# A change to a kernel

A Trainium2 kernel in raw Bass. Each change is traced through the code before it is run; then its result is given, and at the end why.

## The inputs

From the reference program:

~~~python
kernel_name = 'mk_gnn_preln_d1_gnn_r32_a49891'
_drawn_inputs = setup_inputs
def setup_inputs(seed: int=0):
    np.random.seed(seed)
    _w = jnp.asarray
    def _rec_inputs():
        import jax
        import jax.numpy as jnp
        _gk = jax.random.key(seed)
        x = -0.0006008 + 1.001 * jax.random.normal(jax.random.fold_in(_gk, 1), (3125, 256), jnp.float32)
        src = jax.random.randint(jax.random.fold_in(_gk, 2), (50000,), 0, 3125, jnp.int32)
        dst = jnp.minimum((3125 * jax.random.uniform(jax.random.fold_in(_gk, 3), (50000,)) ** 2.0).astype(jnp.int32), 99999)
        _o = jnp.argsort(dst, stable=True)
        src = src[_o]
        dst = dst[_o]
        return (x, src, dst)
    x, src, dst = _rec_inputs()
    def _L0_gnn_setup():
        import jax, jax.numpy as jnp
        import numpy as np
        N_NODES = 10000
        N_EDGES = 10000
        IN_CH = 256
        LATENT = 128
        OUT_CH = 256
        def _glorot(key, fan_in, fan_out):
            s = jnp.sqrt(2.0 / (fan_in + fan_out)).astype(jnp.float32)
            return jax.random.normal(key, (fan_in, fan_out), dtype=jnp.float32) * s
        def _sage_conv(x, src, dst, Wl, Wr, b):
            n = x.shape[0]
            agg = jax.ops.segment_sum(x[src], dst, num_segments=n)
            deg = jax.ops.segment_sum(jnp.ones_like(dst, dtype=x.dtype), dst, num_segments=n)
            mean = agg / jnp.maximum(deg, 1.0)[:, None]
            return mean @ Wl + x @ Wr + b
        key = jax.random.key(seed)
        ks = jax.random.split(key, 16)
        x = jax.random.normal(ks[0], (N_NODES, IN_CH), dtype=jnp.float32)
        edge_index = jax.random.randint(ks[1], (2, N_EDGES), 0, N_NODES, dtype=jnp.int64)
        dims = [(IN_CH, 2 * LATENT), (2 * LATENT, LATENT), (LATENT, 2 * LATENT), (2 * LATENT, OUT_CH)]
        params = {}
        for i, (fi, fo) in enumerate(dims, start=1):
            params[f'Wl{i}'] = _glorot(ks[2 + 3 * (i - 1)], fi, fo)
            params[f'Wr{i}'] = _glorot(ks[3 + 3 * (i - 1)], fi, fo)
            params[f'b{i}'] = jnp.zeros((fo,), dtype=jnp.float32)
        return {'x': x, 'edge_index': edge_index, **params}
    _L0_gnn_all = _L0_gnn_setup()
    _L0_gnn_in = {k: v for k, v in _L0_gnn_all.items() if k in ('Wl1', 'Wr1', 'b1', 'Wl2', 'Wr2', 'b2', 'Wl3', 'Wr3', 'b3', 'Wl4', 'Wr4', 'b4')}
    del _L0_gnn_all
    return {'x': x, 'src': src, 'dst': dst, 'L0_gnn_Wl1': _L0_gnn_in['Wl1'], 'L0_gnn_Wr1': _L0_gnn_in['Wr1'], 'L0_gnn_b1': _L0_gnn_in['b1'], 'L0_gnn_Wl2': _L0_gnn_in['Wl2'], 'L0_gnn_Wr2': _L0_gnn_in['Wr2'], 'L0_gnn_b2': _L0_gnn_in['b2'], 'L0_gnn_Wl3': _L0_gnn_in['Wl3'], 'L0_gnn_Wr3': _L0_gnn_in['Wr3'], 'L0_gnn_b3': _L0_gnn_in['b3'], 'L0_gnn_Wl4': _L0_gnn_in['Wl4'], 'L0_gnn_Wr4': _L0_gnn_in['Wr4'], 'L0_gnn_b4': _L0_gnn_in['b4']}
def setup_inputs(seed=0):
    import zlib
    import numpy as np
    out = dict(_drawn_inputs(seed))
    spreads = {'L0_gnn_b1': (0.0, 0.1),
     'L0_gnn_b2': (0.0, 0.1),
     'L0_gnn_b3': (0.0, 0.1),
     'L0_gnn_b4': (0.0, 0.1)}
    factors = {}
    for name, (base, spread) in spreads.items():
        noise = np.random.default_rng([zlib.crc32(name.encode()), seed]).standard_normal(out[name].shape)
        drawn = base * np.exp(spread * noise) if base else spread * noise
        out[name] = jnp.asarray(drawn.astype(out[name].dtype))
    for name, factor in factors.items():
        out[name] = (out[name] * factor).astype(out[name].dtype)
    return out
~~~

## The kernel

This version passes the check below. Parts that the changes do not touch are left out, as marked.

~~~python
import concourse.bass as bass
from concourse import mybir
from contextlib import ExitStack, contextmanager
class Order:
    def __init__(self, engine, semaphore):
        self.engine, self.semaphore, self.count, self.before = engine, semaphore, 0, 0
    def after(self, instruction):
        instruction.then_inc(self.semaphore, 1)
        self.count += 1
        self.engine.wait_ge(self.semaphore, self.before + self.count)
    @contextmanager
    def rounds(self, done_rounds, per_round, n_rounds):
        start = self.count
        self.before, self.count = done_rounds * per_round + start, 0
        yield
        assert self.count == per_round, (self.count, per_round)
        self.before, self.count = 0, start + per_round * n_rounds
def sage_stack_kernel(nc, x, src, dst, Wl1, Wr1, b1, Wl2, Wr2, b2, Wl3, Wr3, b3, Wl4, Wr4, b4, out):
# ... lines 19 to 162 left out
    def script(q):
        steps = [("step", (w, i)) for w in FILLS[q] for i in range(steps_of([w]))]
        work = []
        for k in range(NT):
            work += [("sum", k)]
            if q == 1 and k in FIRST_LIN_K:
                work += [("lin", 4 * FIRST_LIN_K.index(k) + j) for j in range(4)]
# ... lines 170 to 200 left out
    with ctx:
# ... lines 202 to 360 left out
        lin_ps = pb("lin_ps", [P, 2, 512], f32)
# ... lines 362 to 366 left out
        dve_order = sem("dve_order")
# ... lines 368 to 384 left out
        step_tables = sem("step_tables")
# ... lines 386 to 409 left out
        root_made = sem("root_made")
        shift_made = sem("shift_made")
        h0_made = sem("h0_made")
        h0_high = sem("h0_high")
        h0_low = sem("h0_low")
        h0_turned = sem("h0_turned")
        h0T_copied = sem("h0T_copied")
        hot_made = sem("hot_made")
        hot_used = sem("hot_used")
        window_stored = sem("window_stored")
        batch_made = sem("batch_made")
        batch_used = sem("batch_used")
        heavy_key_made = sem("heavy_key_made")
        heavy_counted = sem("heavy_counted")
        heavy_stored = sem("heavy_stored")
        degree_done = sem("degree_done")
        degree_inverted = sem("degree_inverted")
        degree_turned = sem("degree_turned")
        wr2_loaded = sem("wr2_loaded")
        late_loaded = sem("late_loaded")
        rdeg_made = sem("rdeg_made")
        rdeg_stored = sem("rdeg_stored")
        h0T_stored = [sem(f"h0T_stored_{i}") for i in range(NCH)]
        hT_stored = [None] + [sem(f"hT{i}_stored") for i in range(1, 4)]
        L = range(5)
        self_loaded = [sem(f"self_loaded_{i}") for i in L]
        rdeg_loaded = [sem(f"rdeg_loaded_{i}") for i in L]
        agg_done = [sem(f"agg_done_{i}") for i in L]
        agg_scaled = [sem(f"agg_scaled_{i}") for i in L]
        lin_done = [sem(f"lin_done_{i}") for i in L]
        relu_done = [sem(f"relu_done_{i}") for i in L]
        high_done = [sem(f"high_done_{i}") for i in L]
        low_done = [sem(f"low_done_{i}") for i in L]
        turned = [sem(f"turned_{i}") for i in L]
        turn_copied = [sem(f"turn_copied_{i}") for i in L]
        H_stored = sem("H_stored")
        narrow_done = sem("narrow_done")
        summed = sem("summed")
        H_loaded = [sem(f"H_loaded_{i}") for i in range(NCH - 1)]
        x4_loaded = sem("x4_loaded")
        x4_biased = sem("x4_biased")
        out_made = sem("out_made")
        out_stored = sem("out_stored")
        AGG = [0, 2, 1, 1, 2]
        SELF = [0, 2, 2, 1, 2]
        NEW = [0, 2, 1, 2, 2]
        TURNS = [0, 1, 1, 2, 0]
        LIN = [0, 2, 1, 2, 2]
        NW = 12
        CONSTS_RANK = 8
        CONSTS_FIRST = CONSTS_RANK + 3 + sum(r[4] == 0 for r in RUNS)
        CONSTS_NEXT = CONSTS_FIRST + sum(r[4] == 1 for r in RUNS)
        CONSTS_TURN = CONSTS_NEXT + 1
        CONSTS = CONSTS_TURN + 9
        LATE_KEYS = sum(r[4] > 1 for r in RUNS)
        LATE_CONSTS = len(FOURS) + 1
        LATE = 16 * 5
        x4 = newH[:, :, :, :].rearrange("p t h f -> p (t h f)").bitcast(f32).rearrange("p (t f) -> p t f", t=TPC)
        FULL = (CH, TPC)
        LAST = (TAIL, 1)
        def newH_flat(width):
            return newH[:, :, :, :].rearrange("p t h f -> p (t h f)")[:, 0:TPC * width].rearrange(
                "p (t w) -> p t w", t=TPC)
        def chunk_at(q):
            return ORDER[q] if isinstance(q, int) else q * -1 + NFULL
        def size_of(c):
            return LAST if isinstance(c, int) and c == NFULL else FULL
        def both(q, full, last):
            return full * q - (full - last if not isinstance(q, int) or q > 1 else 0)
        FIRST_BANK = [0, 0, 1, 0, 1]
        def over_places(eng, do, first):
            do(1, 1 - first)
            do(2, first)
            with eng.Fori(1, NCH // 2) as i:
                do(2 * i + 1, 1 - first)
                do(2 * i + 2, first)
        def chunk_cols(c, n):
            return bass.ds(c * CH, n)
        REST_AT = {1: (2, 6, 11), 2: (2, 10), 3: (2, 6, 9)}
        DEGREE_TURN_K, DEGREE_COPY_K = 12, 13
# ... lines 490 to 496 stand in the diff
        H0_LATE_K = (1, 4, 7, 10)
        RANK_K = 2
        CUT_K, CUT_SUM_K, TAKE_K, INVERT_K = 1, 4, 7, (9, 11, 13, 16)
        cuts = [partsT[:, :, :].rearrange("p a b -> p (a b)"),
                newH[:, 0:TPC // 2, :, :].rearrange("p t h f -> p (t h f)")]
        def cuts_of(part):
            first, n, slot, at, wide = part
            return cuts[slot][:, at:at + n * (wide + 1)].rearrange("p (s d) -> p s d", d=wide + 1)
        def wait_h0T(eng, *places):
            for j in places or range(NCH):
                eng.wait_ge(h0T_stored[j], 16)
        def h0_ps(j):
            if j < 3:
                return lin_ps[:, 0, :], lin_ps[:, 1, :]
            return (degree_ps, turn_bank) if j % 2 else (window_ps[:, 0, :], window_ps[:, 1, :])
        def square_ps(i):
            return (turn_bank, lin_ps[:, 0, :], lin_ps[:, 1, :])[i]
        def table_ps(turn, n):
            banks = ((agg_ps[:, 0, :], agg_ps[:, 1, :]), (lin_ps[:, 0, :], lin_ps[:, 1, :]), (degree_ps, turn_bank),
                     (degree_ps, turn_bank), (degree_ps, turn_bank))[turn]
            return [bank[:, 0:n] for bank in banks]
        EDGE_DMAS = 1 + (RFULL > RWIDE) + RP - RFULL
        def load_rows(eng, rows_, edges, loaded, pads):
            eng.dma_start(rows_[0:RWIDE, :], bass.AP(edges.tensor, 0, [[REACH, RWIDE], [1, RLEN]])).then_inc(loaded, 16)
            eng.wait_ge(pads_set, pads)
            if RFULL > RWIDE:
                eng.dma_start(rows_[RWIDE:RFULL, :],
                              bass.AP(edges.tensor, REACH * RWIDE, [[REACH, RFULL - RWIDE], [1, RLEN]])
                              ).then_inc(loaded, 16)
            for at in range(RFULL, RP):
                eng.dma_start(rows_[at:at + 1, 0:E - at * REACH],
                              edges[at * REACH:E].rearrange("(p e) -> p e", p=1)).then_inc(loaded, 16)
        block = ctx.enter_context(nc.Block())
        @block.sync
        def _(sp):
            load_rows(sp, dst_rows, dst, dst_loaded, 1)
            def load_x(c):
                n, t = size_of(c)
                if n == CH:
                    sp.dma_start(x_in[c], x_chunk(c)).then_inc(x_loaded[c], 16)
                else:
                    sp.wait_ge(tail_cleared, 1)
                    for at in (0, TWIN):
                        sp.dma_start(x_in[c][at:at + n, 0, :], x[c * CH:N, :]).then_inc(x_loaded[c], 16)
            def x_chunk(c):
                return x[chunk_cols(c, CH), :].rearrange("(t p) f -> p t f", p=P)
            def store_h0T(j):
                c = ORDER[j]
                n, t = size_of(c)
                sp.wait_ge(h0T_copied, 2 * (j + 1))
                sp.dma_start(hT_d[0][:, :, chunk_cols(c, n)], x_T[c][:, :, 0:n]).then_inc(h0T_stored[j], 16)
            for c in ORDER:
                load_x(c)
            nw = 0
            def small(dst_ap, src_ap, scattered=False):
                nonlocal nw
                nw += 1
                sp.dma_start(dst_ap, src_ap, allow_slow_non_contiguous=scattered).then_inc(weights_loaded, 16)
            for i, w in enumerate((Wl1, Wr1)):
                small(W14[:, i, :, :], w.rearrange("(k p) n -> p k n", p=P))
            for i, w in enumerate((Wl2, Wr2)):
                small((Wl2_sb[:, :, :], Wr2s)[i], w.rearrange("(k p) n -> p k n", p=P))
            for i, w in enumerate((Wl3, Wr3)):
                small(W3s[i], w)
            small(bT[:, 0:2], b1.rearrange("(k p) -> p k", p=P), True)
            small(bT[:, 2:3], b2.rearrange("(k p) -> p k", p=P), True)
            small(bT[:, 3:5], b3.rearrange("(k p) -> p k", p=P), True)
            for i, b in enumerate((b1, b2, b3)):
                small(bias_rows[i][:, 0:b.shape[0]],
                      b.rearrange("(o n) -> o n", o=1).broadcast_to([P, b.shape[0]]))
            assert nw == NW
            for l in (1, 2, 3, 4):
                def load_self(q, l=l):
                    c = chunk_at(q)
                    n, t = size_of(c)
                    if l == 1 and isinstance(q, int) and q <= 2:
                        wait_h0T(sp, *((q,) if q < 2 else ()))
                    sp.dma_start(selfT[:, 0:SELF[l], 0:n], hT_d[l - 1][:, 0:SELF[l], chunk_cols(c, n)]
                                 ).then_inc(self_loaded[l], 16)
                def double_tail(q):
# ... lines 577 to 684 left out
                if l == 1:
                    for q in range(2, NCH - 2):
                        after(q)
                    sp.wait_ge(degree_inverted, BY_STEPS)
# ... lines 689 to 802 left out
        def _(dve):
# ... lines 804 to 897 left out
            def step_keys(turn, piece, win_key, key, tile):
# ... lines 899 to 903 left out
                v.tensor_tensor(step_key[:, a:b, :], twice(key[:, 0:n], n), twice(tile[:, 0:n], n), ALU.add
                                ).then_inc(step_tables, 1)
            def early_tables(piece):
# ... lines 907 to 914 left out
                dve.wait_ge(step_tables, piece + 1)
            def edge_tables():
# ... lines 917 to 919 left out
                v.scalar_tensor_tensor(out=edge_key[:, 0:TUSED], in0=table_ps(2, TUSED)[1], scalar=float(NT),
                                       in1=tile_i[:, 0:TUSED], op0=ALU.mult, op1=ALU.add).then_inc(step_tables, 1)
                dve.wait_ge(step_tables, 3)
            def late_tables(piece):
                a, b = PIECES[piece]
                if piece == 3:
                    dve.wait_ge(step_sources, 1)
                    dve.wait_ge(step_tables, 4)
# ... lines 928 to 1046 left out
            def heavy_of(q):
# ... lines 1048 to 1072 left out
                def note(c, w):
                    dve.wait_ge(rdeg_cleared, ORDER.index(c) + 1 - BY_STEPS)
# ... lines 1075 to 1079 left out
                for c in DUE[q]:
                    if ORDER.index(c) < BY_STEPS:
# ... lines 1082 to 1142 left out
            def degrees(q):
# ... lines 1144 to 1148 left out
                v.reciprocal(rdeg_columns[0:rows_, q, 0:t], rdeg_columns[0:rows_, q, 0:t]).then_inc(degree_inverted, 1)
# ... lines 1150 to 1172 left out
            for q in range(NCH):
                for kind, k in script(q):
# ... lines 1175 to 1188 left out
                    if q >= BY_STEPS and k in INVERT_K:
                        invert_degrees(q, INVERT_K.index(k))
# ... lines 1191 to 1196 left out
                if q == 1:
                    load_heavy(dve, regs, 1)
                    dve.wait_ge(step_tables, 5)
# ... lines 1200 to 1241 left out
        def _(act):
# ... lines 1243 to 1250 left out
            def h0_root(j):
                c = ORDER[j]
                n, t = size_of(c)
                act.wait_ge(moments_made, BEFORE[j + 1])
                a.activation(rstd[:, c, 0:t], moments[c][:, 0:t, 1], ACT.Sqrt, bias=eps[:, 0:1],
                             scale=H0_SCALE ** -2).then_inc(root_made, 1)
            def h0_relu(j, tiles):
                c = ORDER[j]
                n, t = size_of(c)
                act.wait_ge(shift_made, j + 1)
                for i in tiles:
                    if i < t:
                        a.activation(x_in[c][:, i, :], x_in[c][:, i, :], ACT.Relu, bias=shift[:, c, i:i + 1],
                                     scale=rstd[:, c, i:i + 1]).then_inc(h0_made, 1)
            def h0_high_part(j):
                c = ORDER[j]
                n, t = size_of(c)
                act.wait_ge(h0_made, BEFORE[j + 1])
                a.activation(H[:, c * TPC:c * TPC + t, 0, :], x_in[c][:, 0:t, :], ACT.Copy).then_inc(h0_high, 1)
            def h0_copy(j):
                c = ORDER[j]
                n, t = size_of(c)
                act.wait_ge(h0_turned, 2 * j + 2)
                act.wait_ge(h0_low, j + 1)
                for f in range(2):
                    a.activation(x_T[c][:, f, 0:t * P], h0_ps(j)[f][:, 0:t * P], ACT.Copy, scale=1 / H0_SCALE
                                 ).then_inc(h0T_copied, 1)
# ... lines 1278 to 1281 left out
                    ins = a.activation(into[j], square_ps(i)[:, j * width:(j + 1) * width], ACT.Sqrt)
                ins.then_inc(norms_made, 1)
            def root_row(i):
                act.wait_ge(rows_summed, i + 1)
                a.activation(rownorm[:, 2 * i + 1:2 * i + 2], rownorm[:, 2 * i:2 * i + 1], ACT.Sqrt
                             ).then_inc(rows_rooted, 1)
            def step(w, i):
                if i < steps_of([w]) - 1:
                    return
                act.wait_ge(hot_used, HOT_AT[w] + steps_of([w]))
                a.activation(counts[:, :, 2 * w * WIN:2 * (w + 1) * WIN].rearrange("p t (a w) -> p a t w", a=2),
                             window_ps[:, FILL_AT[w] % 2, 0:2 * KEYS].rearrange("p (a w t) -> p a t w", a=2, w=WIN),
                             ACT.Copy).then_inc(window_stored, 1)
            regs = heavy_registers(act, "act")
            done_heavy = act.alloc_register("act_heavy")
            act.reg_mov(done_heavy, 0)
            def heavy_of(q):
                def store(w, first, n):
                    act.wait_ge(heavy_counted, act.snap(done_heavy, min_val=0, max_val=NWIN) + 1)
                    a.activation(counts[:, :, bass.ds(w * WIN, WIN)],
                                 window_ps[:, 0, 0:KEYS].rearrange("p (w t) -> p t w", w=WIN),
                                 ACT.Copy).then_inc(heavy_stored, 1)
                    act.reg_add(done_heavy, done_heavy, 1)
                for c in DUE.get(q, []):
                    heavy_windows(act, c, regs, store)
            def copy_degrees(q):
                n, t = size_of(chunk_at(q))
                act.wait_ge(degree_turned, q + 1)
                if q > 0:
                    act.wait_ge(agg_scaled[1], 2 * q)
                a.activation(rdeg[:, 0:n], degree_ps[:, 0:n], ACT.Copy).then_inc(rdeg_made, 1)
            def relu(l, q):
                n, t = size_of(chunk_at(q))
                bias = {1: 0, 2: 2, 3: 3}[l]
                if not isinstance(q, int) or q > 0:
                    act.wait_ge(hT_stored[l], 16 * q)
                    act.wait_ge(low_done[l], TURNS[l] * q)
                elif l > 1:
                    act.wait_ge(hT_stored[l - 1], 16 * NCH)
                for h in range(NEW[l]):
                    if l == 2:
                        act.wait_ge(summed, q + 1)
                        source = newT[:, 1, 0:n]
                    else:
                        act.wait_ge(lin_done[l], NEW[l] * q + h + 1)
                        source = lin_ps[:, h, 0:n]
                    a.activation(newT[:, h, 0:n], source, ACT.Relu, bias=bT[:, bias + h:bias + h + 1]
                                 ).then_inc(relu_done[l], 1)
            def high_part(l, q, h):
                n, t = size_of(chunk_at(q))
                if l == 1 and q == 0:
                    act.wait_ge(scales_made, 1)
                if l == 1:
                    act.wait_ge(narrow_done, q + 1)
                    if q + 1 >= BY_STEPS and q + 1 < NCH:
                        act.wait_ge(cuts_summed, q + 2 - BY_STEPS)
                else:
                    act.wait_ge(relu_done[l], NEW[l] * q + h + 1)
                if not (isinstance(q, int) and q == 0 and h == 0):
                    act.wait_ge(turned[l], TURNS[l] * q + h)
                a.activation(partsT[:, 0, 0:n], (lin_ps if l == 1 else newT)[:, h, 0:n], ACT.Copy,
                             scale=scale[:, l - 1:l]).then_inc(high_done[l], 1)
            def whole_sources(turn, n, into):
                act.wait_ge(steps_turned, turn + 1)
                if turn == 4:
                    act.wait_ge(step_tables, 4)
                a.activation(into[:, 0:n], table_ps(turn, n)[0], ACT.Copy, bias=float(SRC_MID)
                             ).then_inc(src_whole, 1)
            def spread_sources(piece):
                p0, p1 = PIECES[piece]
                act.wait_ge(within_cut, piece + 2)
                a.activation(step_src[:, p0:p1, :], within_late[:, 0:p1 - p0].unsqueeze(2).broadcast_to(
                    [P, p1 - p0, 2]), ACT.Copy).then_inc(step_sources, 1)
            def first_rows(part, cols, ps):
                act.wait_ge(rank_summed, part)
                a.activation(lo[:, cols], ps, ACT.Relu, bias=below_ones[:, 0:1]).then_inc(lo_made, 1)
            first_rows(1, slice(CUT, BOUNDS), degree_ps[:, 0:BOUNDS - CUT])
            first_rows(2, slice(MID, CUT), turn_bank[:, 0:CUT - MID])
            h0_root(0)
            between = {1: lambda: h0_relu(0, (0, 1)), 2: lambda: h0_relu(0, (2, 3)), 3: lambda: h0_high_part(0),
# ... lines 1362 to 1368 stand in the diff
                    between[i]()
            load_heavy(act, regs, 0)
            heavy_of(-1)
            act.wait_ge(step_tables, 3)
            def h0_whole(j):
                h0_relu(j, range(TPC))
                h0_high_part(j)
            def late_sources(piece):
                p0, p1 = PIECES[piece]
                whole_sources(piece + 1, p1 - p0, whole_late)
# ... lines 1379 to 1390 stand in the diff
                            11: lambda: h0_copy(6), 14: lambda: high_part(1, 0, 0), 23: lambda: copy_degrees(1)}
            for q in range(NCH):
                if q == 2:
                    load_heavy(act, regs, 1)
                    wait_h0T(act)
                for kind, k in script(q):
                    if kind == "step":
                        step(*k)
                    if kind != "sum":
                        continue
                    if q == 0 and k in first_round:
                        first_round[k]()
                    if q == 1 and k in second_round:
                        second_round[k]()
                    if q < 2:
                        continue
                    if k == DEGREE_COPY_K and q < BY_STEPS:
                        copy_degrees(q)
                    if k == RELU_K:
                        relu(1, q - 1)
                    if k == HIGH_K:
                        high_part(1, q - 1, 0)
                heavy_of(q)
            relu(1, NCH - 1)
            high_part(1, NCH - 1, 0)
            for l in (2, 3):
                def place(q, bank):
                    relu(l, q)
                    for h in range(TURNS[l]):
                        high_part(l, q, h)
                place(0, FIRST_BANK[l])
                over_places(act, place, FIRST_BANK[l])
        @block.tensor
        def _(pe):
            m = nc.tensor.matmul
            def sum_below(below, ps, n, at=0):
                for g in range(RG):
                    last = m(ps[:, 0:n], ones16[0:RP, :], below[g][:, at:at + n], start=(g == 0), stop=(g == RG - 1))
                last.then_inc(rank_summed, 1)
            def select_rows(turn, picks, n, at=0):
                for rows_, ps in zip((src16, dst16), table_ps(turn, n)):
                    for g in range(RG):
                        last = m(ps, rows_[0:RP, g * FINE:g * FINE + P], picks[g][:, at:at + n], start=(g == 0),
                                 stop=(g == RG - 1))
                last.then_inc(steps_turned, 1)
            def select_edges():
                for rows_, ps in zip((src16, dst16), table_ps(2, TUSED)):
                    for j in range(REACH // P):
                        last = m(ps[:, j:TUSED:REACH // P], rows_[0:RP, j * P:(j + 1) * P], ident16[0:RP, 0:RP],
                                 start=True, stop=True)
                last.then_inc(steps_turned, 1)
            pe.wait_ge(consts_made, CONSTS_RANK)
            pe.wait_ge(below_made, 1)
            sum_below([below_high[0:RP, g, :] for g in range(RG)], degree_ps, BOUNDS - CUT)
            pe.wait_ge(below_made, 2)
            sum_below([below_mid[0:RP, g, :] for g in range(RG)], turn_bank, CUT - MID)
            pe.wait_ge(rows_shifted, 2)
            pe.wait_ge(steps_chosen, 1)
            select_rows(0, [chosen_first[0:RP, g, :] for g in range(RG)], FIRST)
            pe.wait_ge(steps_chosen, 2)
            select_rows(1, [chosen_next[0:RP, g, :] for g in range(RG)], NEXT - FIRST)
            pe.wait_ge(consts_made, CONSTS_TURN)
            def h0_turn(j):
                c = ORDER[j]
                n, t = size_of(c)
                pe.wait_ge(h0_made, BEFORE[j + 1])
                if j > 0:
                    pe.wait_ge(h0T_copied, 2 * j)
                for f in range(2):
                    for i in range(t):
                        last = nc.tensor.transpose(h0_ps(j)[f][:, i * P:(i + 1) * P],
                                                   x_in[c][:, i, f * P:(f + 1) * P], ident32[:, :])
                    last.then_inc(h0_turned, 1)
            def squares(i):
                sq, width, halves = ((wsq1, D, 2), (wsq2, F2, 2), (wsq3, D, 1))[i]
                pe.wait_ge(squares_made, 2)
                pe.wait_ge(step_tables, 3)
                pe.wait_ge(consts_made, CONSTS + 1)
                if i == 1:
                    pe.wait_ge(degree_inverted, 1)
# ... lines 1471 to 1503 left out
            def heavy_of(q):
# ... lines 1505 to 1519 left out
                def count(c, w):
                    place = ORDER.index(c)
# ... lines 1522 to 1530 left out
                for c in DUE[q]:
                    if ORDER.index(c) < BY_STEPS:
# ... lines 1533 to 1549 left out
                n, t = size_of(chunk_at(q))
                pe.wait_ge(agg_scaled[l], AGG[l] * (q + 1))
                pe.wait_ge(self_loaded[l], 16 * (q + 1))
                if l == 2 and isinstance(q, int) and q == 0:
                    pe.wait_ge(wr2_loaded, 16)
                if l == 3 and isinstance(q, int) and q == 0:
                    pe.wait_ge(late_loaded, LATE)
                if l == 4:
                    if not isinstance(q, int) or q > 0:
                        pe.wait_ge(out_made, both(q, 2, 1))
                    for g in range(2 if n == CH else 1):
                        for i in range(2 if n == CH else 1):
                            rows_ = P if n == CH else n
                            node = (2 * g + i) * P
                            ops = [(aggT[:, k, node:node + rows_], W14[:, 0, k, :]) for k in range(2)]
                            ops += [(selfT[:, k, node:node + rows_], W14[:, 1, k, :]) for k in range(2)]
                            for j, (h, w) in enumerate(ops):
                                last = m(lin_ps[0:rows_, g, i * D:(i + 1) * D], h, w, start=(j == 0),
                                         stop=(j == len(ops) - 1))
                        last.then_inc(lin_done[4], 1)
                    return
                if l > 1 and (not isinstance(q, int) or q > 0):
                    pe.wait_ge(relu_done[l], NEW[l] * q)
                if l == 1:
                    for j in range(8):
                        lin_part(q, j)
                    return
                for h in range(1 if l == 2 else 2):
                    cols = slice(h * P, (h + 1) * P)
                    if l == 2:
                        ops = [(Wr2_sb[:, k, :], selfT[:, k, 0:n]) for k in range(2)]
                    else:
                        ops = [(W3[:, 0, cols], aggT[:, 0, 0:n]), (W3[:, 1, cols], selfT[:, 0, 0:n])]
                    for i, (w, r) in enumerate(ops):
                        last = m(lin_ps[:, h, 0:n], w, r, start=(i == 0), stop=(i == len(ops) - 1))
                    last.then_inc(lin_done[l], 1)
            def narrow_part(q, k):
                n, t = size_of(chunk_at(q))
                if k == 0:
                    pe.wait_ge(relu_done[1], 2 * (q + 1))
                last = m(lin_ps[:, 0, 0:n], Wl2_sb[:, k, :], newT[:, k, 0:n], start=(k == 0), stop=(k == 1))
                if k == 1:
                    last.then_inc(narrow_done, 1)
            def narrow(q):
                for k in range(2):
                    narrow_part(q, k)
            def turn(l, q, h):
                n, t = size_of(chunk_at(q))
                pe.wait_ge(low_done[l], TURNS[l] * q + h + 1)
                if not (isinstance(q, int) and q == 0 and h == 0):
                    pe.wait_ge(turn_copied[l], TURNS[l] * q + h)
                if n == CH:
                    for i in range(t):
                        for part in range(2):
                            last = nc.tensor.transpose(turn_ps[:, 2 * i + part, :],
                                                       partsT[:, part, i * P:(i + 1) * P], ident16[:, :])
                else:
                    last = nc.tensor.transpose(turn_ps[0:STACK, 0, :], partsT[:, 0, 0:STACK], ident16[:, :])
                last.then_inc(turned[l], 1)
            def add_sources(l, q, bank, k, first, final, halves=None):
                c = chunk_at(q)
                n, t = size_of(c)
                if l == 1:
                    k = TILES[k]
                rows_, parts = (STACK, 1) if k == NT - 1 else (P, 2)
                if l == 1 and k == NT - 1:
                    pe.wait_ge(tail_doubled, 16 * (q + 1))
                tile = H_tiles(l, k, 1)[0:rows_, 0, :, :]
                for h in halves or range(AGG[l]):
                    for part in range(parts):
                        last = m((agg_ps, window_ps)[bank][:, h, 0:n], tile[:, part, h * P:(h + 1) * P],
                                 counts[0:rows_, k, chunk_cols(c, n)], start=first and part == 0,
                                 stop=final and part == parts - 1)
                        if l == 1 and first and h == 0 and part == 0:
                            last.then_inc(chunk_begun, 1)
                    if final:
                        last.then_inc(agg_done[l], 1)
            def add_degrees(q):
                c = chunk_at(q)
                n, t = size_of(c)
# ... lines 1630 to 1635 stand in the diff
                    pe.wait_ge(low_done[1], q - 1)
                for i in range(t):
                    for k in range(NT):
                        of = slice(0, TAIL if k == NT - 1 else P)
                        last = m(lin_ps[0:rows_, 0, 2 * i:2 * i + 2], counts[of, k, bass.ds((c * TPC + i) * P, rows_)],
                                 ones16[of, 0:2], start=(k == 0), stop=(k == NT - 1))
                last.then_inc(degree_done, 1)
            def sum_cuts(q):
                pe.wait_ge(cuts_made, q - BY_STEPS + 1)
                if q == BY_STEPS:
                    pe.wait_ge(rdeg_made, BY_STEPS)
                else:
                    pe.wait_ge(degrees_taken, q - BY_STEPS)
                for col, slot, at, n, k, wide in edge_cuts(ORDER[q])[0]:
                    size = wide + 1
                    of = cuts[slot][:, at:at + n * k * size].rearrange("p (n k d) -> p n k d", k=k, d=size)
                    for i in range(k):
                        for j, one in enumerate((ones16[:, :], minus_one[:, 0:1].broadcast_to([P, P]))):
                            last = m(degree_ps[:, col:col + n * wide], one, of[:, :, i, j:j + wide],
                                     start=(i == 0 and j == 0), stop=(i == k - 1 and j == 1))
                last.then_inc(cuts_summed, 1)
            def turn_degrees(q):
                n, t = size_of(chunk_at(q))
                rows_ = P if n == CH else n
                pe.wait_ge(degree_inverted, q + 1)
                if q >= 1:
                    pe.wait_ge(rdeg_made, q)
                for i in range(t):
                    last = m(degree_ps[:, i * P:i * P + rows_], rdeg_columns[0:rows_, q, i:i + 1].broadcast_to([rows_, P]),
                             ident32[0:rows_, 0:rows_], start=True, stop=True)
                last.then_inc(degree_turned, 1)
            for i, w in enumerate(FILLS[-1]):
                if i == 14:
                    pe.wait_ge(lo_made, 2)
                    pe.wait_ge(consts_made, CONSTS)
# ... lines 1671 to 1676 stand in the diff
            for q in range(NCH):
                if q == 2:
                    load_heavy(pe, regs, 1)
                    pe.wait_ge(step_tables, 5)
                pe.wait_ge(window_stored, filled_after(q - 1))
                if q < BY_STEPS:
                    add_degrees(q)
                else:
                    pe.wait_ge(low_done[1], q - 1)
                if q >= 1:
                    pe.wait_ge(agg_scaled[1], 2 * q)
                for kind, k in script(q):
                    if kind == "step":
                        step(*k)
                    if kind == "half":
                        add_sources(1, q, 0, k, k == 0, k == NT - 1, halves=(1,))
                    if kind == "lin":
                        lin_part(q - 1, k)
                    if kind == "narrow":
                        narrow_part(q - 1, k)
                    if kind != "sum":
                        continue
                    if k == 1 and 0 < q < BY_STEPS:
                        pe.wait_ge(degree_inverted, q + 1)
                    if k == CUT_SUM_K and q >= BY_STEPS:
# ... lines 1702 to 1709 stand in the diff
                        pe.wait_ge(below_made, 2 + RG)
                        pe.wait_ge(step_tables, 3)
                        sum_below([picks[0:RP, :] for picks in below_low], degree_ps, MID)
                    if q == 0 and k in SELECT_K:
                        piece = 2 + SELECT_K.index(k)
                        pe.wait_ge(lo_made, 3)
                        pe.wait_ge(norms_made, 1)
                        pe.wait_ge(steps_chosen, piece + 1)
                        pe.wait_ge(step_tables, piece + 1)
                        select_rows(piece + 1, [picks[0:RP, :] for picks in chosen_late[piece - 2]],
                                    PIECES[piece][1] - PIECES[piece][0])
                    if q == 1 and k in H0_LATE_K:
                        if k == H0_LATE_K[0]:
                            pe.wait_ge(rdeg_made, 1)
                            pe.wait_ge(step_tables, 5)
                        h0_turn(3 + H0_LATE_K.index(k))
                    if q == 1 and k == TURN_K:
                        pe.wait_ge(h0T_copied, 2 * NCH)
                    add_sources(1, q, 0, k, k == 0, k == NT - 1, halves=(0,))
                    if k == (FIRST_DEGREE_TURN_K, LAST_DEGREE_TURN_K, DEGREE_TURN_K, NT, NT, NT, NT)[q]:
                        turn_degrees(q)
                    if q >= 1 and k == TURN_K:
                        turn(1, q - 1, 0)
                heavy_of(q)
            def rest(l, q):
                return {1: {1: [lambda: lin(1, q)], 8: [lambda: narrow(q)], 14: [lambda: turn(1, q, 0)]},
                        2: {6: [lambda: lin(2, q)], 18: [lambda: turn(2, q, 0)]},
                        3: {6: [lambda: lin(3, q)], 16: [lambda: turn(3, q, 0)], 22: [lambda: turn(3, q, 1)]},
                        4: {4: [lambda: lin(4, q)]}}[l]
            def first_rests(l):
                return {2: {2: [lambda: lin(2, 0)], 8: [lambda: turn(2, 0, 0)],
                            13: [lambda: lin(2, 1)], 19: [lambda: turn(2, 1, 0)]},
                        3: {2: [lambda: lin(3, 0)], 8: [lambda: turn(3, 0, 0)], 12: [lambda: turn(3, 0, 1)],
                            15: [lambda: lin(3, 1)], 19: [lambda: turn(3, 1, 0)], 22: [lambda: turn(3, 1, 1)]},
                        4: {2: [lambda: lin(4, 0)], 10: [lambda: lin(4, 1)]}}[l]
            for l in (2, 3, 4):
                def place(q, bank):
                    between = rest(l, q - 1)
                    if isinstance(q, int):
                        between = first_rests(l) if q == 2 else {}
                    if not isinstance(q, int) or q > 1:
                        pe.wait_ge(agg_scaled[l], AGG[l] * (q - 1))
                    else:
                        pe.wait_ge(agg_scaled[l - 1], AGG[l - 1] * NCH)
                    for k in range(NT):
                        add_sources(l, q, bank, k, k == 0, k == NT - 1)
                        for do in between.get(k, []):
                            do()
                pe.wait_ge(agg_scaled[l - 1], AGG[l - 1] * (NCH - 1))
                tiles = [(j, k) for j, c in enumerate(ORDER) for k in range(c * TPC, min((c + 1) * TPC, NT))]
                left = [do for _, dos in sorted(rest(l - 1, NCH - 1).items()) for do in dos]
                for i, (j, k) in enumerate(tiles):
                    if i in REST_AT[l - 1]:
                        left.pop(0)()
                    if l == 2 and j < NCH - 1:
                        pe.wait_ge(H_loaded[j], 16)
                    else:
                        pe.wait_ge(turn_copied[l - 1], TURNS[l - 1] * (j + 1))
                    add_sources(l, 0, FIRST_BANK[l], k, i == 0, i == NT - 1)
                over_places(pe, place, FIRST_BANK[l])
            lin(4, NCH - 1)
_INS = ['x', 'src', 'dst'] + [f'L0_gnn_{w}{i}' for i in (1, 2, 3, 4) for w in ('Wl', 'Wr', 'b')]
def kernel(**inputs):
    import numpy as _np
    import concourse.bacc as _bacc
    from concourse import mybir as _mybir
    from concourse.bass_utils import run_bass_kernel_spmd as _run
    nc = _bacc.Bacc("TRN2", target_bir_lowering=False, num_devices=1, dynamic_dma_scratch_size=1024)
    arrays, args = {}, []
    for name in _INS:
        a = _np.ascontiguousarray(inputs[name])
        arrays[f"in_{name}_dram"] = a
        args.append(nc.dram_tensor(f"in_{name}_dram", a.shape, _mybir.dt.from_np(a.dtype), kind="ExternalInput").ap())
    args.append(nc.dram_tensor("out_0_dram", inputs['x'].shape, _mybir.dt.float32, kind="ExternalOutput").ap())
    sage_stack_kernel(nc, *args)
    r = _run(nc, [arrays], core_ids=[0])
    return r.results[0]["out_0_dram"]
~~~

## The check

Each version is built for the chip and then run in the instruction-level simulator with its race detector on. The run must end, and the outputs must be finite and agree with the reference within bounds. A version can fail by a data race, a semaphore race, a deadlock, NaN or inf, wrong values, a read of memory that it has not written, or a refusal by the build. The simulator fills memory that was never written with NaN and refuses most reads of bytes that still belong to an earlier tile.

## Change 1, to the kernel above

~~~diff
--- before.py
+++ after.py
@@ -490,7 +490,8 @@
         RELU_K, HIGH_K = 4, 12
         LOW_K, DEGREE_K, COPY_K = 14, 0, 20
         assert len(FILLS[-1]) == 32
-        H0_TURN_K = (14, 16, 18)
+        H0_FILL = {22: 0, 28: 1}
+        H0_TURN_K = 5
         SQUARES_K = (9, 10, 11)
         FIRST_DEGREE_TURN_K, LAST_DEGREE_TURN_K = 24, 22
         SELECT_K = (13, 19)
@@ -1362,7 +1363,8 @@
                        5: lambda: h0_root(1), 10: lambda: (h0_relu(1, (0,)), h0_high_part(1)),
                        13: lambda: h0_root(2), 16: lambda: whole_sources(2, TUSED, whole[1]),
                        18: lambda: h0_relu(2, (0, 1)), 19: lambda: h0_relu(2, (2, 3)),
-                       20: lambda: h0_high_part(2), 31: lambda: h0_root(3)}
+                       20: lambda: h0_high_part(2), 24: lambda: h0_copy(0), 30: lambda: h0_copy(1),
+                       31: lambda: h0_root(3)}
             for i, w in enumerate(FILLS[-1]):
                 step(w, steps_of([w]) - 1)
                 if i in between:
@@ -1379,12 +1381,13 @@
             first_round = {0: lambda: h0_whole(3), 2: lambda: (h0_root(4), first_rows(3, slice(0, MID),
                                                                                       degree_ps[:, 0:MID])),
                            4: lambda: h0_relu(4, (0, 1)), 5: lambda: h0_relu(4, (2, 3)), 6: lambda: h0_high_part(4),
+                           7: lambda: h0_copy(2),
                            9: lambda: h0_root(5), 10: lambda: (norms(0), norms(1)),
                            11: lambda: (norms(2), h0_relu(5, (0, 1))), 12: lambda: h0_relu(5, (2, 3)),
                            13: lambda: (h0_high_part(5), h0_root(6)), 14: lambda: late_sources(2),
-                           15: lambda: (h0_copy(0), h0_relu(6, (0, 1))), 16: lambda: h0_relu(6, (2, 3)),
-                           17: lambda: (h0_high_part(6), h0_copy(1)), 18: lambda: spread_sources(2),
-                           19: lambda: h0_copy(2), 20: lambda: late_sources(3), 23: lambda: spread_sources(3),
+                           15: lambda: h0_relu(6, (0, 1)), 16: lambda: h0_relu(6, (2, 3)),
+                           17: lambda: h0_high_part(6), 18: lambda: spread_sources(2),
+                           20: lambda: late_sources(3), 23: lambda: spread_sources(3),
                            24: lambda: copy_degrees(0)}
             second_round = {1: lambda: h0_copy(3), 3: lambda: root_row(0), 4: lambda: h0_copy(4),
                             5: lambda: root_row(1), 6: lambda: relu(1, 0), 8: lambda: h0_copy(5),
@@ -1630,6 +1633,7 @@
                 rows_ = P if n == CH else n
                 if q == 0:
                     pe.wait_ge(step_tables, 2)
+                    pe.wait_ge(h0T_copied, 4)
                 elif q == 1:
                     pe.wait_ge(h0T_copied, 6)
                 else:
@@ -1671,6 +1675,9 @@
                     select_edges()
                 if i == len(FILLS[-1]) - 2:
                     load_heavy(pe, regs, 0)
+                if i in H0_FILL:
+                    pe.wait_ge(step_tables, 2)
+                    h0_turn(H0_FILL[i])
                 for j in range(steps_of([w])):
                     step(w, j)
             heavy_of(-1)
@@ -1702,8 +1709,8 @@
                         sum_cuts(q)
                     if q == 0 and k in LOW_AT:
                         pe.wait_ge(h0_low, LOW_AT[k])
-                    if q == 0 and k in H0_TURN_K:
-                        h0_turn(H0_TURN_K.index(k))
+                    if q == 0 and k == H0_TURN_K:
+                        h0_turn(2)
                     if q == 0 and k in SQUARES_K:
                         squares(SQUARES_K.index(k))
                     if q == 0 and k == RANK_K:
~~~

### Trace

1. The diff, in order.
 - Constants: `H0_FILL = {22: 0, 28: 1}` is new, and `H0_TURN_K` shrinks from (14, 16, 18) to 5.
 - ACT `between`: `h0_copy(0)` at 24 and `h0_copy(1)` at 30. They read `lin_ps` banks 0 and 1, write `x_T`, and increment `h0T_copied`.
 - ACT `first_round`: `h0_copy(2)` at 7; the copies at 15, 17 and 19 go.
 - PE `add_degrees(0)`: a new wait `h0T_copied` ≥ 4.
 - PE fill loop: at i=22 and 28, a `step_tables` ≥ 2 wait and `h0_turn(0)` or `h0_turn(1)`, which write `lin_ps`.
 - PE round 0: one `h0_turn(2)` at k=5.

2. Counts. Each `h0_copy(j)` makes two increments of `h0T_copied`, in the order 0, 1, 2, still ahead of 3 to 6 in `second_round`. Thus 2, 4, 6, then 8, 10, 12, 14. `h0_turn(1)` waits for 2, `h0_turn(2)` for 4, and `store_h0T(j)` for 2(j+1). `h0_turned` rises by two per turn, and copy j waits for 2j+2. The numbering is consistent, and each index still occurs once.

3. Operands of the early turns. `h0_turn` needs `ident32`. `pe.wait_ge(consts_made, CONSTS_TURN)` stands before the fill loop, and i=14 waits for `CONSTS`, which is CONSTS_TURN+9. The rows of `x_in` are closed by `h0_made` ≥ `BEFORE[j+1]`: ACT finishes `h0_relu(0)` at between 1 and 2. Place 1 is the short chunk, since `h0_relu(1, (0,))` is followed directly by `h0_high_part(1)`; its relu is at 10, before PE's i=28. Place 2 is finished by ACT at 18 and 19, before k=5.

4. Is `lin_ps` free at i=22? The previous writer is `select_rows(1, ...)`, whose `table_ps(1)` is both `lin_ps` banks. The readers are in `early_tables(1)`, and `early_tables(piece)` ends with `dve.wait_ge(step_tables, piece + 1)`. The new wait for 2 is the one that `add_degrees(0)` already used before overwriting bank 0; the `tensor_tensor` that increments takes both keys and tile values, so it follows their extraction. `select_edges` at i=14 uses `degree_ps` and `turn_bank`, not `lin_ps`. Nothing in the printed fill loop writes `lin_ps` between.

5. Can the fill lock up? ACT runs `step(24)`, then `h0_copy(0)`, needing `h0_turned` ≥ 2 (PE at i=22) and `h0_low` ≥ 1 (DVE, after `h0_high_part(0)` at 3). PE at i=28 needs copy 0. PE reaches 28 after windows 24 to 27, which alternate in two `window_ps` banks. Might PE at 26 or 27 need an ACT store held behind copy 0? The store of 24 comes before copy 0; the store of 25 comes after it, but copy 0 needs only PE's i=22, already issued, and DVE. Copy 1 at 30 needs PE's i=28 likewise. No cycle passes through printed lines. The DVE place of `h0_low` is left out.

6. `add_degrees(0)` writes `lin_ps` bank 0 after the loop. `h0T_copied` ≥ 4 means both copies have read both banks. ACT makes these copies inside its own fill loop, before its `heavy_of(-1)` and before anything dependent on `add_degrees`. The new wait closes the reuse and can be met.

7. `h0_turn(2)` at k=5 writes both `lin_ps` banks. Does DVE still read bank 0, the degrees of round 0? Formerly the next writer was `squares(1)` at k=10, with `pe.wait_ge(degree_inverted, 1)`. That wait now comes after the turn, and the k==1 wait is restricted to `0 < q < BY_STEPS`. A direct wait is therefore absent. Indirect ones remain: k=2 waits for `below_made` 2+RG and `step_tables` 3, `LOW_AT` waits for `h0_low`, and window steps consume one-hot tiles. `DEGREE_K` is 0, and `degrees` ends with a reciprocal behind the read; the Trainium skill states VectorE's queue as strict FIFO. A later DVE result consumed by PE before k=5 would order the read. Those DVE lines are left out, so this place stays open rather than shown faulty.

8. `squares(1)` and `squares(2)` write `lin_ps` banks 0 and 1 at k=10 and 11. Has `h0_copy(2)`, ACT k=7, read them? `squares` cannot contain a wait for a copy count, because in the earlier code all copies came after k=14 and would have deadlocked. The remaining path is ACT's window stores: a store in the script after sum 7 must precede PE's reuse of that `window_ps` bank two windows later.
 The earlier code gives a measure. `norms(2)` read `lin_ps` bank 1 at ACT k=11, and `h0_turn(0)` overwrote it at PE k=14 with printed waits for `h0_made` and, at SELECT_K 13, only `norms_made` 1. `norms(1)`, at k=10, was equally uncovered directly. That reuse passed over a distance of three sums, so an indirect ACT-to-PE order spans it. Copy 2 at 7 and `squares(1)` at 10 are also three sums apart, and bank 1 has four. If round 0's windows are spread evenly, the same path closes this reuse; the spacing in `script` is left out.

9. Moving the copies earlier removes no order from the end of round 0. `add_degrees(1)` waits for `h0T_copied` ≥ 6, which now precedes `norms(1)` and `norms(2)` at ACT k=10 and 11. Before it stands `pe.wait_ge(window_stored, filled_after(q - 1))`, satisfied by ACT stores of round 0 including those after k=11; ScalarE's queue is FIFO as well. Values: `norms` reads the squares only after `squares` has overwritten the turned data, and copy 2 needs the turned data before that, as in step 8.

10. Does an earlier write of `x_T` hit live bytes? `h0_copy` waits for `h0_turned` 2j+2 and `h0_low` j+1, so the transposes and the low-part reader of that chunk's `x_in` are finished. Declarations of `x_T` are left out; no printed reader precedes `store_h0T`.

11. Weighing. No count or printed wait cycle fails. Two reuses of `lin_ps` rest on indirect order: degrees before k=5, and copy 2 before `squares(1)`. The latter is the riskiest, closed by the two-window reuse that the earlier norms-to-turn distance also relied on. If either fails, it fails as a data race in PSUM. The forecast leans to a pass, with a data race as the alternative.

Verdict before the run: it passes the check (chance of passing: 60 in 100).

### Result

The version failed with a data race.

~~~text
PsumBankConflict: PSUM bank conflict (core 0): PE WRITE(lin_ps) and the earlier DVE READ(lin_ps) both use PSUM bank 5, partitions 0-31, and nothing orders them: the earlier instruction is DVE instruction #141 and engine PE is only synchronized with DVE instructions through #140.
Prior Instruction I-793 : DVE TensorScalarPtr wait:S[degree_done]>=1 out=[dt.float32@newH_set+828:[[1024, 128], [1, 4]]] in=[dt.float32@lin_ps_set:[[1024, 128], [2, 4]], 1] op0=AluOpType.max reverse0=False op1=AluOpType.bypass reverse1=False apply_transpose=False is_tensor_scalar_addr=False is_scalar_tensor_tensor=False is_tensor_tensor_scan=False negate_second_output=False  update:S[dve_order]++1
Current Instruction I-4174 :  PE Matmult wait:S[h0T_copied]>=4 out=[dt.float32@lin_ps_set:[[1024, 128], [1, 128]]] in=[dt.float32@newH_set+856:[[1024, 128], [1, 128]], dt.float32@counts_set+6272:[[39200, 128], [1, 128]]] start_tensor_calc=True stop_tensor_calc=True is_transpose=True tile_size=(128, 128) tile_position=(0, 0) 
~~~

## Trying a fix

Step 7's open place: `h0_turn(2)`, PE's I-4174, overwrites bank 5 while DVE's `max`, I-793, number 141, may still read; PE knows DVE through 140. The turn needs `degree_inverted` 1. Steps 8 and 9's indirect reuses get direct waits: `h0T_copied` 6, `norms_made` 3.

~~~diff
--- before.py
+++ after.py
@@ -1471,5 +1471,5 @@
                 pe.wait_ge(consts_made, CONSTS + 1)
                 if i == 1:
-                    pe.wait_ge(degree_inverted, 1)
+                    pe.wait_ge(h0T_copied, 6)
                 for j in range(2):
                     for k in range(halves):
@@ -1637,4 +1637,5 @@
                 elif q == 1:
                     pe.wait_ge(h0T_copied, 6)
+                    pe.wait_ge(norms_made, 3)
                 else:
                     pe.wait_ge(low_done[1], q - 1)
@@ -1711,4 +1712,5 @@
                         pe.wait_ge(h0_low, LOW_AT[k])
                     if q == 0 and k == H0_TURN_K:
+                        pe.wait_ge(degree_inverted, 1)
                         h0_turn(2)
                     if q == 0 and k in SQUARES_K:
~~~

The reciprocal raises `degree_inverted` behind the `max`, so the turn follows the read. `squares(1)` then waits for copy 2 at ACT k=7, and `add_degrees(1)` for the three norms at k=10 and 11. Every increment is due earlier in program order, so a deadlock is unlikely, though the place of `h0_low` is left out. A hidden reader of `x_T`'s bytes, met by the earlier copy 2, is the main remaining risk; a pass is favoured. Chance of passing: 80 in 100.

The patched version passed the check.

The run confirms that the message's read is closed; the version was not run on a chip. The `degree_inverted` wait before `h0_turn(2)` closes it. The `h0T_copied` 6 and `norms_made` 3 waits answer no message, so the patch may add more order than needed. They give up any freedom PE had to pass `squares(1)` before copy 2, or `add_degrees(1)` before the norms. The early turns and copies stay.

## Why change 1 failed

The deciding rule comes from the Trainium skill's page "PSUM — Partial Sum Buffer": two engines on one bank and quadrant need an order. Before the change the `degree_inverted` wait in `squares(1)`, at the first writer of `lin_ps` after `add_degrees(0)`, supplied it. If the two accesses overlapped on a chip, `PSUM_COLLISION` with wrong read data could follow, and an early overwrite would give wrong degrees. Whether they would overlap was not run.

The trace in hindsight. Step 7 found the exact pair and saw that no direct wait was left, then let it go: "so this place stays open rather than shown faulty". Its sentence "Indirect ones remain" is the false step: by the message, neither the waits it lists nor any other wait of PE before the transpose ordered the read. The printed evidence pointed the other way: the change put a writer of `lin_ps` five sums ahead of the wait in `squares(1)`.

Step 11's "Two reuses of `lin_ps` rest on indirect order" repeats the false step for the degrees. It then ranked the reuse from copy 2 to `squares(1)` as riskiest. The patched version gives that reuse a direct wait, so its pass does not tell whether the indirect order would have held.

Step 8's inference from "a distance of three sums" is not a proof of order. Step 9 is right that `h0T_copied` >= 6 no longer comes after `norms(1)` and `norms(2)`; it rests their order before `add_degrees(1)` on the `window_stored` wait, to which the patched version adds `norms_made` >= 3. The move did take away the order that the `h0T_copied` wait gave there, so "removes no order" rests on left-out lines such as `filled_after`, and neither run tells whether it holds. Step 2's counts hold.

To carry over. When a writer of a shared PSUM bank moves earlier, list every access of another engine to the same bank and quadrants that the write must follow, and find, before the new place, a wait or a chain of waits that orders each; a wait that stays behind at the old first writer does not protect the moved one.
